# Move the q/k inverse norms of the attention phase from GpSimd to VectorE and reorder the attention schedule on ScalarE, VectorE and GpSimd

A Trainium2 kernel in raw Bass, reviewed for correctness before it was run.

## The reference

~~~python
import numpy as np
import jax
import jax.numpy as jnp
def _softmax(x, axis=-1):
    return jax.nn.softmax(x, axis=axis)
def _gelu(x):
    return jax.nn.gelu(x, approximate=True)
def _silu(x):
    return jax.nn.silu(x)
def _sigmoid(x):
    return jax.nn.sigmoid(x)
def _layernorm(x, axis=-1, eps=1e-05):
    m = jnp.mean(x, axis=axis, keepdims=True)
    v = jnp.var(x, axis=axis, keepdims=True)
    return (x - m) / jnp.sqrt(v + eps)
def _scatter_add(tgt, idx, src, axis=0):
    return tgt.at[idx].add(src)
def _segment_sum(src, seg, n):
    return jax.ops.segment_sum(src, seg, n)
kernel_name = 'mk_macaron_d1_jaxref_r8_d968ab'
def setup_inputs(seed: int=0):
    np.random.seed(seed)
    _w = jnp.asarray
    def _L0_attn_setup():
        import jax, jax.numpy as jnp
        import numpy as np
        D_MODEL = 128
        N_HEADS = 4
        N_KV_HEADS = 2
        HEAD_DIM = D_MODEL // N_HEADS
        N_REP = N_HEADS // N_KV_HEADS
        EPS_RMS = 1e-06
        EPS_NORM = 1e-12
        def _rmsnorm(x, w):
            var = jnp.mean(jnp.square(x), axis=-1, keepdims=True)
            return x * jax.lax.rsqrt(var + EPS_RMS) * w
        def _l2norm(x):
            n = jnp.sqrt(jnp.sum(jnp.square(x), axis=-1, keepdims=True))
            return x / jnp.maximum(n, EPS_NORM)
        key = jax.random.key(seed)
        ks = jax.random.split(key, 8)
        B, L = (2, 512)
        s = 0.02
        return {'x': jax.random.normal(ks[0], (B, L, D_MODEL), dtype=jnp.float32), 'norm_w': jnp.ones((D_MODEL,), dtype=jnp.float32), 'Wq': jax.random.normal(ks[1], (D_MODEL, N_HEADS * HEAD_DIM), dtype=jnp.float32) * s, 'Wk': jax.random.normal(ks[2], (D_MODEL, N_KV_HEADS * HEAD_DIM), dtype=jnp.float32) * s, 'Wv': jax.random.normal(ks[3], (D_MODEL, N_KV_HEADS * HEAD_DIM), dtype=jnp.float32) * s, 'Wo': jax.random.normal(ks[4], (N_HEADS * HEAD_DIM, D_MODEL), dtype=jnp.float32) * s, 'gate': jnp.asarray(0.1, dtype=jnp.float32), 'log_temperature': jnp.asarray(np.log(10.0), dtype=jnp.float32)}
    _L0_attn_in = _L0_attn_setup()
    def _L0_ffn_setup():
        import jax, jax.numpy as jnp
        import numpy as np
        DIM = 128
        HIDDEN = 384
        SCALE = 1.0 / 127.0
        def _dequant(w_int, dtype):
            return w_int.astype(dtype) * jnp.asarray(SCALE, dtype)
        key = jax.random.key(seed)
        k_x, k_g, k_u, k_d = jax.random.split(key, 4)
        x = jax.random.normal(k_x, (4, 256, DIM), dtype=jnp.float32)
        w_gate = jax.random.randint(k_g, (HIDDEN, DIM), -127, 128, dtype=jnp.int32)
        w_up = jax.random.randint(k_u, (HIDDEN, DIM), -127, 128, dtype=jnp.int32)
        w_down = jax.random.randint(k_d, (DIM, HIDDEN), -127, 128, dtype=jnp.int32)
        return {'x': x, 'w_gate': w_gate, 'w_up': w_up, 'w_down': w_down}
    _L0_ffn_in = _L0_ffn_setup()
    _d = {'L0_attn_x': _L0_attn_in['x'], 'L0_attn_norm_w': _L0_attn_in['norm_w'], 'L0_attn_Wq': _L0_attn_in['Wq'], 'L0_attn_Wk': _L0_attn_in['Wk'], 'L0_attn_Wv': _L0_attn_in['Wv'], 'L0_attn_Wo': _L0_attn_in['Wo'], 'L0_attn_gate': _L0_attn_in['gate'], 'L0_attn_log_temperature': _L0_attn_in['log_temperature'], 'L0_ffn_w_gate': _L0_ffn_in['w_gate'], 'L0_ffn_w_up': _L0_ffn_in['w_up'], 'L0_ffn_w_down': _L0_ffn_in['w_down']}
    _x0 = _d['L0_attn_x']
    _d['L0_attn_x'] = jax.random.normal(jax.random.fold_in(jax.random.key(seed), 1), (8, 1024, 128), dtype=_x0.dtype)
    del _x0
    return _d
def reference(L0_attn_x, L0_attn_norm_w, L0_attn_Wq, L0_attn_Wk, L0_attn_Wv, L0_attn_Wo, L0_attn_gate, L0_attn_log_temperature, L0_ffn_w_gate, L0_ffn_w_up, L0_ffn_w_down):
    def _L0_attn_ref(x, norm_w, Wq, Wk, Wv, Wo, gate, log_temperature):
        import jax, jax.numpy as jnp
        import numpy as np
        D_MODEL = 128
        N_HEADS = 4
        N_KV_HEADS = 2
        HEAD_DIM = D_MODEL // N_HEADS
        N_REP = N_HEADS // N_KV_HEADS
        EPS_RMS = 1e-06
        EPS_NORM = 1e-12
        def _rmsnorm(x, w):
            var = jnp.mean(jnp.square(x), axis=-1, keepdims=True)
            return x * jax.lax.rsqrt(var + EPS_RMS) * w
        def _l2norm(x):
            n = jnp.sqrt(jnp.sum(jnp.square(x), axis=-1, keepdims=True))
            return x / jnp.maximum(n, EPS_NORM)
        B, L, D = x.shape
        h = _rmsnorm(x, norm_w)
        q = (h @ Wq).reshape(B, L, N_HEADS, HEAD_DIM).transpose(0, 2, 1, 3)
        k = (h @ Wk).reshape(B, L, N_KV_HEADS, HEAD_DIM).transpose(0, 2, 1, 3)
        v = (h @ Wv).reshape(B, L, N_KV_HEADS, HEAD_DIM).transpose(0, 2, 1, 3)
        if N_REP > 1:
            k = jnp.repeat(k, N_REP, axis=1)
            v = jnp.repeat(v, N_REP, axis=1)
        q = _l2norm(q)
        k = _l2norm(k)
        scale = jnp.exp(log_temperature)
        attn = jnp.einsum('bhqd,bhkd->bhqk', q, k) * scale
        causal = jnp.tril(jnp.ones((L, L), dtype=bool))
        attn = jnp.where(causal, attn, -jnp.inf)
        attn = jax.nn.softmax(attn, axis=-1)
        out = jnp.einsum('bhqk,bhkd->bhqd', attn, v).transpose(0, 2, 1, 3).reshape(B, L, D)
        out = out @ Wo
        return x + gate * out
    def _L0_ffn_ref(x, w_gate, w_up, w_down):
        import jax, jax.numpy as jnp
        import numpy as np
        DIM = 128
        HIDDEN = 384
        SCALE = 1.0 / 127.0
        def _dequant(w_int, dtype):
            return w_int.astype(dtype) * jnp.asarray(SCALE, dtype)
        wg = _dequant(w_gate, x.dtype)
        wu = _dequant(w_up, x.dtype)
        wd = _dequant(w_down, x.dtype)
        gate = jnp.einsum('bsd,hd->bsh', x, wg)
        up = jnp.einsum('bsd,hd->bsh', x, wu)
        h = jax.nn.silu(gate) * up
        return jnp.einsum('bsh,dh->bsd', h, wd)
    x = L0_attn_x
    x = x + 0.5 * _L0_ffn_ref(_layernorm(x, axis=-1), L0_ffn_w_gate, L0_ffn_w_up, L0_ffn_w_down)
    x = x + _L0_attn_ref(_layernorm(x, axis=-1), L0_attn_norm_w, L0_attn_Wq, L0_attn_Wk, L0_attn_Wv, L0_attn_Wo, L0_attn_gate, L0_attn_log_temperature)
    x = x + 0.5 * _L0_ffn_ref(_layernorm(x, axis=-1), L0_ffn_w_gate, L0_ffn_w_up, L0_ffn_w_down)
    return x
_drawn_inputs = setup_inputs
def setup_inputs(seed=0):
    import zlib
    import numpy as np
    out = dict(_drawn_inputs(seed))
    spreads = {'L0_attn_norm_w': (1.0, 0.6)}
    factors = {'L0_attn_Wq': 64.0, 'L0_attn_Wk': 64.0, 'L0_attn_Wv': 64.0, 'L0_attn_Wo': 64.0}
    for name, (base, spread) in spreads.items():
        noise = np.random.default_rng([zlib.crc32(name.encode()), seed]).standard_normal(out[name].shape)
        drawn = base * np.exp(spread * noise) if base else spread * noise
        out[name] = jnp.asarray(drawn.astype(out[name].dtype))
    for name, factor in factors.items():
        out[name] = (out[name] * factor).astype(out[name].dtype)
    return out
~~~

## The kernel before

This version passed the check below.

Parts that the change does not touch are left out, as marked.

~~~python
import concourse.bass as bass
from concourse import mybir
from contextlib import ExitStack
dt = mybir.dt
ALU = mybir.AluOpType
ACT = mybir.ActivationFunctionType
AXX = mybir.AxisListType.X
def macaron_kernel(nc, x, norm_w, wq, wk, wv, wo, gate, log_temp, w_gate, w_up, w_down, out):
    f32, f16, bf16, i32 = dt.float32, dt.float16, dt.bfloat16, dt.int32
    P = 128
    B, L, D = x.shape
    HID = w_gate.shape[0]
    NJ = HID // P
    DQ, DK = wq.shape[1], wk.shape[1]
    HD = 32
    NH, NKV = DQ // HD, DK // HD
    NQK = NH + NKV
    TPC = 4
    CH = TPC * P
    NT = B * L // P
    NC = NT // TPC
    TPB = L // P
    QCS = L // CH
    LN_EPS, RMS_EPS, L2_MIN = 1e-5, 1e-6, 1e-12
    QSCALE = 64.0
    HOT = 32.0
    MASKED = -3e38
# ... lines 28 to 30 left out
    with ctx:
        def sb(name, shape, d=f32):
            return ctx.enter_context(nc.sbuf_tensor(name, shape, d))
        def sem(name):
            return ctx.enter_context(nc.semaphore(name))
        X = sb("X", [P, NT, D])
        ident16 = sb("ident16", [P, P], f16)
        ident32 = sb("ident32", [P, P])
        causal = sb("causal", [P, P], bf16)
        ones32 = sb("ones32", [P, HD])
        eps_ln = sb("eps_ln", [P, TPC])
        eps_rms = sb("eps_rms", [P, TPC])
        one = sb("one", [P, TPC])
        minus = sb("minus", [P, TPC])
        nhalf = sb("nhalf", [P, TPC * NQK])
        w_int = sb("w_int", [P, 3 * NJ, P], i32)
        w_flt = sb("w_flt", [P, 3 * NJ, P])
        w_nat = sb("w_nat", [P, 2, 3 * NJ, P], f16)
        WT = sb("WT", [P, 2, 3 * NJ, P], f16)
        qkvo = sb("qkvo", [P, DQ + 2 * DK + D])
        QKVO = sb("QKVO", [P, 2, DQ + 2 * DK + D], f16)
        NQKV = DQ + 2 * DK
        normw = sb("normw", [P, 1])
        colmax = sb("colmax", [P, 4])
        m4 = sb("m4", [4, 4])
        pw = sb("pw", [P, 4])
        ipw = sb("ipw", [P, 4])
        lomax = sb("lomax", [P, 1])
        lo1 = sb("lo1", [1, 1])
        loflag = sb("loflag", [1, 1], i32)
        hotflag = sb("hotflag", [1, 1], i32)
        k_silu = sb("k_silu", [P, 1])
        k_isilu = sb("k_isilu", [P, 1])
# ... lines 64 to 70 left out
        MV = [sb(f"MV{i}", [P, TPC, 2]) for i in range(2)]
        RS = [sb(f"RS{i}", [P, TPC]) for i in range(2)]
        NM = [sb(f"NM{i}", [P, TPC]) for i in range(2)]
        NB = [sb(f"NB{i}", [P, TPC]) for i in range(2)]
        XN = [sb(f"XN{i}", [P, TPC, P]) for i in range(2)]
        XT = [sb(f"XT{i}", [P, 2, CH], f16) for i in range(2)]
        NW = 1
        WD = sb("WD", [P, NW, P])
        SG = sb("SG", [P, NJ, CH])
        H = [sb(f"H{i}", [P, NJ, CH]) for i in range(2)]
        HH = [sb(f"HH{i}", [P, NJ - NW, CH], f16) for i in range(2)]
        HL = [sb(f"HL{i}", [P, NJ - NW, CH], f16) for i in range(2)]
        AMV = [sb(f"AMV{i}", [P, TPC, 2]) for i in range(2)]
        AN = [sb(f"AN{i}", [P, TPC, P]) for i in range(2)]
        AS = [sb(f"AS{i}", [P, 2, TPC, P], f16) for i in range(2)]
        rv = [sb(f"rv{i}", [P, TPC]) for i in range(2)]
        RMS = [sb(f"RMS{i}", [P, TPC]) for i in range(2)]
        A1 = [sb(f"A1{i}", [P, TPC]) for i in range(2)]
        B1 = [sb(f"B1{i}", [P, TPC]) for i in range(2)]
        SQ = sb("SQ", [P, TPC, NQK * HD])
        SS = [sb(f"SS{i}", [P, TPC, NQK]) for i in range(2)]
        R = [sb(f"R{i}", [P, TPC, NQK]) for i in range(2)]
        QN = [sb(f"QN{i}", [P, TPC, NQK, HD]) for i in range(2)]
        ST = [sb(f"ST{i}", [P, NQK, TPC, 4, HD], f16) for i in range(2)]
        QKT = [sb(f"QKT{i}", [P, QCS, NQK, CH], f16) for i in range(2)]
        V = [sb(f"V{i}", [P, TPB, NQKV]) for i in range(2)]
        PT = [sb(f"PT{i}", [P, NH, CH]) for i in range(2)]
        PVS = sb("PVS", [P, 2, CH])
        RD = sb("RD", [P, CH])
        MX = sb("MX", [P, 2, TPC, NH])
        MN = sb("MN", [P, TPC, NH])
        bridge = sb("bridge", [P, 1])
        ON = sb("ON", [P, CH])
        OH = sb("OH", [P, CH], f16)
        OL = sb("OL", [P, CH], f16)
        ps = ctx.enter_context(nc.psum_tensor("ps", [P, 8, CH], f32))
        bank = [ps[:, 2 * i:2 * i + 2, :] for i in range(4)]
        G, U = ps[:, 0:NJ, :], ps[:, NJ:2 * NJ, :]
        XP = bank[3][:, 0, :]
        DN = bank[3][:, 1, :].rearrange("p (t d) -> p t d", t=TPC)
        SCORES = bank[0:2]
        PVD = bank[2][:, :, :]
        MB = [bank[3][:, i, :] for i in range(2)]
        w_bank = [bank[2][:, 0, :], bank[2][:, 1, :], bank[0][:, 1, :]]
        s_xin = [sem(f"s_xin{i}") for i in range(2)]
        (s_w, s_wo_in, s_one, s_wready, s_wprep, s_wt, s_wpe, s_kact, s_const) = [sem("s_" + n) for n in (
            "w", "wo_in", "one", "wready", "wprep", "wt", "wpe", "kact", "const")]
        (s_stat, s_rstd, s_xn, s_xp, s_xh, s_xl, s_gate, s_up, s_silu, s_h, s_hh, s_hl, s_dn,
         s_res, s_out, s_wd) = [sem("s_" + n) for n in (
            "stat", "rstd", "xn", "xp", "xh", "xl", "gate", "up", "silu", "h", "hh", "hl", "dn",
            "res", "out", "wd")]
        (a_stat, a_rstd, a_coef, a_xn, a_y, a_xh, a_xl, a_sq, a_ss, a_r, a_qn, a_hi, a_h2, a_lo, a_full,
         a_free, a_cp, a_s, a_exp, a_pv, a_pvc, a_rd, a_on, a_oh, a_ol, a_mx) = [sem("a_" + n) for n in (
            "stat", "rstd", "coef", "xn", "y", "xh", "xl", "sq", "ss", "r", "qn", "hi", "h2", "lo",
            "full", "free", "cp", "s", "exp", "pv", "pvc", "rd", "on", "oh", "ol", "mx")]
        d_x, d_t, d_u = [[sem(f"{n}{i}") for i in range(2)] for n in ("d_x", "d_t", "d_u")]
        block = ctx.enter_context(nc.Block())
        def drive(eng, step, n, head, tail):
            for i in range(head):
                step(i, i)
            with eng.Fori(0, (n - head - tail) // 2) as it:
                for u in range(2):
                    step(head + u, it * 2 + (head + u))
            for i in range(n - tail, n):
                step(i, i)
        def pipeline(eng, ops, early=(), after={}):
            lo, hi = min(o for o, _ in ops), max(o for o, _ in ops)
            first = 2 - lo
            first += (NC - hi - first) % 2
            def step(k, c):
                for off, op in ops:
                    if 0 <= k + off < NC and (op, k + off) not in early:
                        op(k + off, c + off)
            for i in range(-hi, first):
                step(i, i)
            with eng.Fori(0, (NC - hi - first) // 2) as it:
                for u in range(2):
                    step(first + u, it * 2 + (first + u))
            for i in range(NC - hi, NC - lo):
                step(i, i)
                if i in after:
                    after[i]()
        def tiles(c):
            return X[:, bass.ds(c * TPC, TPC), :] if not isinstance(c, int) else \
                X[:, c * TPC:(c + 1) * TPC, :]
        def tile(c, t):
            if isinstance(c, int):
                return X[:, c * TPC + t, :]
            return X[:, bass.ds(c * TPC + t, 1), :].rearrange("p t d -> p (t d)")
        def ffn_dve(e, ph, when, after={}):
            def stats(k, c):
                if ph == 0:
                    e.wait_ge(s_xin[k % 2], (c - k % 2) * 8 + 16)
# ... lines 164 to 182 left out
            def hidden(k, c):
# ... lines 184 to 188 left out
                e.scalar_tensor_tensor(H[k % 2][:, :, :], SG[:, :, :], k_isilu[:, 0:1], U,
                                       ALU.mult, ALU.mult).then_inc(s_h, 1)
            def residual(k, c):
                e.wait_ge(s_dn, c + NC * ph + 1)
                e.scalar_tensor_tensor(tiles(c), DN, k_ffn[:, 0:1], tiles(c),
                                       ALU.mult, ALU.add).then_inc(s_res, 1)
            stages = (stats, sums_there, aggregate)
            early = [[(op, 0) for op in stages], [(op, 1) for op in stages]]
# ... lines 197 to 206 left out
        def ffn_pool(e, ph, when, after={}):
            def rstd(k, c):
                g = c + NC * ph
                e.wait_ge(s_stat, 2 * g + 2)
# ... lines 211 to 232 left out
        def ffn_act(e, ph, when, after={}):
            def normalise(k, c):
                g = c + NC * ph
                e.wait_ge(s_rstd, 4 * g + 4)
# ... lines 237 to 241 left out
                i.then_inc(s_xn, 1)
            def x_hi(k, c):
                g = c + NC * ph
                e.wait_ge(s_xp, g + 1)
# ... lines 246 to 258 left out
            if when == 0:
                for op, c in early:
                    op(c, c)
                return
            pipeline(e, [(0, silu), (2, x_hi), (3, normalise), (0, h_hi)], early, after)
        def ffn_pe(e, ph, low, when=1):
            def x_t(k, c):
# ... lines 266 to 290 left out
            def down(k, c):
                g = c + NC * ph
                e.wait_ge(s_hl, g + 1)
                if k >= 1 or ph:
                    e.wait_ge(s_res, g)
                if ph == 0 and k == 0:
                    e.wait_ge(s_wd, 1)
                passes = [(hp, wp, j) for hp, wp in [(0, 0), (1, 0)] + [(0, 1)] * low
                          for j in range(NW, NJ)]
                for a, (hp, wp, j) in enumerate(passes):
                    for t in range(TPC):
                        e.matmul(DN[:, t, :],
                                 (HH, HL)[hp][k % 2][:, j - NW, t * P:(t + 1) * P],
                                 WT[:, wp, 2 * NJ + j, :], start=a == 0 and t == 0,
                                 stop=False, skip_group_check=True)
                for j in range(NW):
                    for t in range(TPC):
                        i = e.matmul(DN[:, t, :], H[k % 2][:, j, t * P:(t + 1) * P], WD[:, j, :],
                                     start=False, stop=j == NW - 1, skip_group_check=True)
                i.then_inc(s_dn, 1)
            early = [(x_t, 0)]
            if when == 0:
                x_t(0, 0)
                return
            pipeline(e, [(1, gate_), (-1, down), (1, up), (3, x_t)], early)
        groups = [(qc, i) for qc in range(QCS) for i in range(TPC * (qc + 1))]
        NG = len(groups)
        G0 = TPC
        USES = {1: [("qkv", 0, 0), ("qkv", 0, 1)], 2: [("qkv", 1, 0), ("qkv", 1, 1)],
                3: [("wo", 1)], 8: [("rows", 0), ("wo", 0)], 11: [("rows", 1)]}
        MOVED = {1: [], 2: [], 3: USES[1], 4: USES[2]}
        FIRST = [("qkv", h, c) for h in range(2) for c in range(2)] + [("rows", 0)]
        LATE = [("rows", 1)]
        def row_uses(half):
            return [("m", half, h, t, kb) for h in range(NH) for t in range(TPC)
                    for kb in range(half + 1)]
        def bank_uses(shift):
            def planned(us):
                return [v for u in us
                        for v in ([u] if u[0] != "rows" else row_uses(u[1]) if shift else [])]
            def uses_in(k, g):
                us = MOVED.get(g, USES.get(g, [])) if k == 0 else USES.get(g, [])
                return planned([u for u in us if not (u[0] != "wo" and k == B - 1)
                                and not (u == ("wo", 1) and k == 0)])
            seq = [(None, u) for u in planned(FIRST) + planned(LATE)] + \
                  [(k, u) for k in range(B) for g in range(NG) for u in uses_in(k, g)] + \
                  [(B, ("wo", 1))]
            reads = {a_cp: 0, a_free: 0}
            USE = {}
            for n, (k, u) in enumerate(seq):
                s = a_cp if u[0] == "qkv" else a_free
                reads[s] += 1
                USE[k, u] = (n, s, reads[s])
            in_batch = [u for g in range(NG) for u in uses_in(1, g)]
            PER = {a_cp: sum(u[0] == "qkv" for u in in_batch),
                   a_free: sum(u[0] != "qkv" for u in in_batch), a_full: len(in_batch)}
            def at_batch(s, k, b, v):
                return v if k is None or isinstance(b, int) else v + (b - k) * PER[s]
            def await_full(e, k, b, u):
                n = USE[k, u][0]
                e.wait_ge(a_full, at_batch(a_full, k, b, n + 1))
                return MB[n % 2]
            def await_read(e, k, b, u):
# ... lines 354 to 359 left out
        def att_pe(e, shift):
            uses_in, _, await_read, seq, USE = bank_uses(shift)
            def scores(k, b, g, hp):
                qc, i = groups[g]
                n = width(g)
                G = b * NG + g
                if k * NG + g >= 1:
                    e.wait_ge(a_exp, 2 * G + hp - 1)
                if hp == 0 and i == 0:
                    e.wait_ge((d_u if shift else d_t)[qc], b * 16 + 16)
                diag = i >= TPC * qc
                for h in range(2):
                    o = SCORES[hp][:, h, 0:n]
                    i_ = e.matmul(o, QKT[k % 2][:, i // TPC, NH + hp, i % TPC * P:(i % TPC + 1) * P],
                                  QKT[k % 2][:, qc, 2 * hp + h, CH - n:CH], start=True, stop=True)
                if diag:
                    for h in range(2):
                        i_ = e.matmul(SCORES[hp][:, h, 0:P], ident16[:, :], causal[:, :], start=False,
                                      stop=True, skip_group_check=True)
                i_.then_inc(a_s, 1)
            def weigh(k, b, g):
                qc, i = groups[g]
                n = width(g)
                G = b * NG + g
# ... lines 384 to 399 left out
            def use(k, b, u):
# ... lines 401 to 429 left out
                else:
                    e.wait_ge(a_ol, rb * 2 + u[1] + 1)
                    for t in range(TPC):
                        for a, (o_, wp) in enumerate([(OH, 0), (OL, 0), (OH, 1)]):
                            i_ = e.matmul(MB[q][:, t * P:(t + 1) * P], o_[:, t * P:(t + 1) * P],
                                          QKVO[:, wp, NQKV:], start=a == 0, stop=a == 2)
                i_.then_inc(a_full, 1)
            first = [u for k, u in seq if k is None and u[:2] != ("m", 1)]
            late = [u for k, u in seq if k is None and u not in first]
# ... lines 439 to 459 left out
        def att_act(e, shift, first=None):
            _, await_full, await_read, _, _ = bank_uses(shift)
            def exps(k, b, g):
                n = width(g)
                G = b * NG + g
                for hp in range(2):
# ... lines 466 to 468 left out
                    e.activation(PT[g % 2][:, 2 * hp:2 * hp + 2, 0:n], SCORES[hp][:, :, 0:n], ACT.Exp,
                                 scale=k_exp[:, 0:1]).then_inc(a_exp, 1)
            def x_hi(m, half):
                e.wait_ge(a_xn, m + 1)
                if m is not half:
                    e.wait_ge(d_x[half], (m - half) * 8)
                e.activation(AS[half][:, 0, :, :], AN[half][:, :, :], ACT.Copy).then_inc(a_xh, 1)
            def qkv_out(kk, m, k, b, half):
                for c in range(2):
                    src = await_full(e, k, b, ("qkv", half, c))
                    t0 = half * TPC + 2 * c
                    e.activation(V[kk % 2][:, t0:t0 + 2, :], src.rearrange("p (t n) -> p t n", t=2),
                                 ACT.Copy).then_inc(a_cp, 1)
                await_read(e, k, b, ("qkv", half, 1))
                t0 = half * TPC
                if not (isinstance(m, int) and m < 1):
                    e.wait_ge(a_ss, 2 * m - 1)
                e.activation(SQ[:, :, :], V[kk % 2][:, t0:t0 + TPC, 0:DQ + DK], ACT.Square)\
                    .then_inc(a_sq, 1)
            def stack_hi(m, half):
                e.wait_ge(a_qn, m + 1)
                if not (isinstance(m, int) and m < 2):
                    e.wait_ge((d_u if shift else d_t)[half], (m - half) * 8)
                e.activation(ST[half][:, :, :, 0, :].rearrange("p h t d -> p t h d"),
                             QN[half][:, :, :, :], ACT.Copy).then_inc(a_hi, 1)
            def o_hi(m):
                e.wait_ge(a_on, m + 1)
                e.activation(OH[:, :], ON[:, :], ACT.Copy).then_inc(a_oh, 1)
            def pv_out(m, G, first=False):
                e.wait_ge(a_pv, G)
                if not first:
                    e.wait_ge(a_on, m)
                for i in range(2):
                    e.activation(PVS[:, i, :], PVD[:, i, :], ACT.Copy).then_inc(a_pvc, 1)
            if first is not None:
                x_hi(first[1], first[1])
                return
            for half in range(2):
                qkv_out(0, half, None, None, half)
            stack_hi(0, 0)
            exps(0, 0, 0)
            stack_hi(1, 1)
            def step(k, b):
                m0 = 2 * (b + 1)
                for g in range(NG):
                    if g == 0 and k >= 1:
                        pv_out(b * 2 - 1, b * NG)
                    if g == G0:
                        pv_out(b * 2, b * NG + G0, k == 0)
                    if g + 1 < NG:
                        exps(k, b, g + 1)
                    elif k + 1 < B:
                        exps(k + 1, b + 1, 0)
                    if g == 2 and k >= 1:
                        o_hi(b * 2 - 1)
                    if g == 6:
                        o_hi(b * 2)
                    if k + 1 < B:
                        if k == 0 and g == 1:
                            for half in range(2):
                                x_hi(2 + half, half)
                        g_ = g - 2 if k == 0 else g
                        if g_ in (1, 2):
                            qkv_out(k + 1, m0 + (g_ == 2), k, b, int(g_ == 2))
                        if g in (5, 7):
                            stack_hi(m0 + (g == 7), int(g == 7))
                    if k + 2 < B and g in (9, 10):
                        x_hi(m0 + 2 + (g == 10), int(g == 10))
            drive(e, step, B, 1, 3)
            pv_out(B * 2 - 1, B * NG)
            ffn_act(e, 1, 0)
            o_hi(B * 2 - 1)
        def att_pool(e, first=None):
            def rstds(m, half):
                e.wait_ge(a_stat, 2 * m + 2)
                if not (isinstance(m, int) and m < 2):
                    e.wait_ge(a_y, m - 1)
                e.tensor_tensor(rv[half][:, :], AMV[half][:, :, 1], eps_ln[:, :], ALU.add).then_inc(a_coef, 1)
                e.wait_ge(a_coef, 5 * m + 1)
                e.tensor_tensor(RMS[half][:, :], rv[half][:, :], eps_rms[:, :], ALU.mult).then_inc(a_coef, 1)
                e.wait_ge(a_coef, 5 * m + 2)
                e.tensor_tensor(RMS[half][:, :], RMS[half][:, :], AMV[half][:, :, 1], ALU.add)
                e.tensor_tensor(rv[half][:, :], rv[half][:, :], nhalf[:, 0:TPC], ALU.pow).then_inc(a_coef, 1)
                e.wait_ge(a_coef, 5 * m + 3)
                e.tensor_tensor(RMS[half][:, :], RMS[half][:, :], nhalf[:, 0:TPC], ALU.pow).then_inc(a_rstd, 1)
                e.tensor_tensor(A1[half][:, :], rv[half][:, :], one[:, :], ALU.add).then_inc(a_coef, 1)
                e.tensor_tensor(B1[half][:, :], rv[half][:, :], AMV[half][:, :, 0], ALU.mult).then_inc(a_coef, 1)
            def x_lo(m, half):
                e.wait_ge(a_xh, m + 1)
                e.tensor_tensor(AS[half][:, 1, :, :], AN[half][:, :, :], AS[half][:, 0, :, :],
                                ALU.subtract).then_inc(a_xl, 1)
            def norms(m, half):
                e.wait_ge(a_ss, 2 * m + 2)
                if not (isinstance(m, int) and m < 2):
                    e.wait_ge(a_qn, m - 1)
                e.tensor_tensor(R[half][:, :, :], SS[half][:, :, :],
                                nhalf[:, :].rearrange("p (t h) -> p t h", t=TPC), ALU.pow)\
                    .then_inc(a_r, 1)
            def stack_lo(m, half):
                e.wait_ge(a_hi, m + 1)
                qn = QN[half].rearrange("p t h d -> p h t d")
                e.tensor_tensor(ST[half][:, 0:NH, :, 2, :], qn[:, 0:NH, :, :],
                                ST[half][:, 0:NH, :, 0, :], ALU.subtract)
                e.tensor_tensor(ST[half][:, NH:NQK, :, 1, :], qn[:, NH:NQK, :, :],
                                ST[half][:, NH:NQK, :, 0, :], ALU.subtract).then_inc(a_lo, 1)
            def o_lo(m):
                e.wait_ge(a_oh, m + 1)
                e.tensor_tensor(OL[:, :], ON[:, :], OH[:, :], ALU.subtract).then_inc(a_ol, 1)
            if first is not None:
                {"rstds": rstds, "x_lo": x_lo}[first[0]](first[1], first[1])
                return
            norms(0, 0)
            stack_lo(0, 0)
            norms(1, 1)
            rstds(2, 0)
            stack_lo(1, 1)
            rstds(3, 1)
            x_lo(2, 0)
            x_lo(3, 1)
            def step(k, b):
                m0 = 2 * (b + 1)
                nxt = k + 1 < B
                if k >= 1:
                    o_lo(b * 2 - 1)
                if nxt:
                    norms(m0, 0)
                    norms(m0 + 1, 1)
                    stack_lo(m0, 0)
                o_lo(b * 2)
                if k + 2 < B:
                    rstds(m0 + 2, 0)
                if nxt:
                    stack_lo(m0 + 1, 1)
                if k + 2 < B:
                    rstds(m0 + 3, 1)
                    x_lo(m0 + 2, 0)
                    x_lo(m0 + 3, 1)
            drive(e, step, B, 1, 3)
            ffn_pool(e, 1, 0)
            o_lo(B * 2 - 1)
        def att_dve(e, shift, first=None):
            _, await_full, await_read, _, _ = bank_uses(shift)
            def stats(m, c, half):
                if not (isinstance(m, int) and m < 2):
                    e.wait_ge(a_coef, 5 * m - 5)
                if not (isinstance(m, int) and m < 1):
                    e.wait_ge(a_stat, 2 * m)
                for t in range(TPC):
                    i = e.bn_stats(bns[:, t, :], tile(c, t))
                i.then_inc(a_stat, 1)
                e.wait_ge(a_stat, 2 * m + 1)
                e.memset(bridge[:, :], 0.0)
                for t in range(TPC):
                    i = e.bn_aggr(AMV[half][:, t, :], bns[:, t, :])
                i.then_inc(a_stat, 1)
            def normalise(m, c, half):
                e.wait_ge(a_rstd, m + 1)
                if not (isinstance(m, int) and m < 2):
                    e.wait_ge(a_xl, m - 1)
                for t in range(TPC):
                    i = e.tensor_scalar(AN[half][:, t, :], tile(c, t), AMV[half][:, t, 0:1],
                                        RMS[half][:, t:t + 1], ALU.subtract, ALU.mult)
                i.then_inc(a_xn, 1)
            def add_norm(m, c, half):
                e.wait_ge(a_coef, 5 * m + 5)
                e.wait_ge(a_xn, m + 1)
                for t in range(TPC):
                    i = e.tensor_scalar(tile(c, t), tile(c, t), A1[half][:, t:t + 1], B1[half][:, t:t + 1],
                                        ALU.mult, ALU.subtract)
                i.then_inc(a_y, 1)
            def sums(m, half):
                e.wait_ge(a_sq, m + 1)
                if not (isinstance(m, int) and m < 2):
                    e.wait_ge(a_r, m - 1)
                e.tensor_reduce(SS[half][:, :, :], SQ[:, :, :].rearrange("p t (h d) -> p t h d", d=HD),
                                AXX, ALU.add).then_inc(a_ss, 1)
                e.wait_ge(a_ss, 2 * m + 1)
                e.tensor_scalar(SS[half][:, :, :], SS[half][:, :, :], 1.0 / (QSCALE * QSCALE), k_lim[:, 0:1],
                                ALU.mult, ALU.max).then_inc(a_ss, 1)
            def unit(kk, m, half):
                e.wait_ge(a_r, m + 1)
                if not (isinstance(m, int) and m < 2):
                    e.wait_ge(a_lo, m - 1)
                t0 = half * TPC
                e.tensor_tensor(
                    QN[half][:, :, :, :],
                    V[kk % 2][:, t0:t0 + TPC, 0:DQ + DK].rearrange("p t (h d) -> p t h d", d=HD),
                    R[half][:, :, :].unsqueeze(3).to_broadcast([P, TPC, NQK, HD]), ALU.mult)\
                    .then_inc(a_qn, 1)
            def stack_hi2(m, half):
                e.wait_ge(a_hi, m + 1)
                if shift:
                    e.memset(ST[half][:, 0:NH, :, 3, 0:2], 0.0)
                e.tensor_copy(ST[half][:, 0:NH, :, 1, :], ST[half][:, 0:NH, :, 0, :])
                e.tensor_copy(ST[half][:, NH:NQK, :, 2, :], ST[half][:, NH:NQK, :, 0, :]).then_inc(a_h2, 1)
            def rows(m, k, b, half):
                if not shift:
                    return
                for _, h, t, kb in [u[1:] for u in row_uses(half)]:
                    src = await_full(e, k, b, ("m", half, h, t, kb))
                    e.tensor_reduce(MX[:, kb, t, h:h + 1], src[:, 0:CH if kb < half else (t + 1) * P],
                                    AXX, ALU.max).then_inc(a_free, 1)
                await_read(e, k, b, ("m", half, NH - 1, TPC - 1, half))
# ... lines 672 to 674 left out
                st = [ST[half][:, 0:NH, :, 3, i].rearrange("p h t -> p t h") for i in range(2)]
                e.tensor_scalar(st[0], MN[:, :, :], -1.0, None, ALU.mult).then_inc(a_mx, 1)
                e.wait_ge(a_mx, 3 * m + 2)
                e.scalar_tensor_tensor(st[1], MN[:, :, :], -1.0, st[0], ALU.mult, ALU.subtract)\
                    .then_inc(a_mx, 1)
            def o_norm(m, first=False):
                e.wait_ge(a_pvc, 2 * m + 2)
                if not first:
                    e.wait_ge(a_ol, m)
                e.reciprocal(RD[:, :], PVS[:, 1, :]).then_inc(a_rd, 1)
                e.wait_ge(a_rd, m + 1)
                e.tensor_tensor(ON[:, :], PVS[:, 0, :], RD[:, :], ALU.mult).then_inc(a_on, 1)
            def wo_out(k, b, u, c):
                src = await_full(e, k, b, u).rearrange("p (t d) -> p t d", t=TPC)
                e.scalar_tensor_tensor(tiles(c), src, k_wo[:, 0:1], tiles(c), ALU.mult, ALU.add)\
                    .then_inc(a_free, 1)
            if first is not None:
                {"stats": stats, "normalise": normalise, "add_norm": add_norm}[first[0]](
                    first[1], first[1], first[1])
                return
            sums(0, 0)
            sums(1, 1)
            stats(2, 2, 0)
            stats(3, 3, 1)
            for half in range(2):
                unit(0, half, half)
                stack_hi2(half, half)
                rows(half, None, None, half)
            for half in range(2):
                normalise(2 + half, 2 + half, half)
            for half in range(2):
                add_norm(2 + half, 2 + half, half)
            def step(k, b):
                m0 = (b + 1) * 2
                nxt = k + 1 < B
                if k >= 1:
                    o_norm(b * 2 - 1)
                if nxt:
                    sums(m0, 0)
                    sums(m0 + 1, 1)
                if k >= 1:
                    wo_out(k, b, ("wo", 1), b * 2 - 1)
                if nxt:
                    unit(k + 1, m0, 0)
                o_norm(b * 2, k == 0)
                if nxt:
                    stack_hi2(m0, 0)
                    if k + 2 < B:
                        stats(m0 + 2, m0 + 2, 0)
                    unit(k + 1, m0 + 1, 1)
                    if k + 2 < B:
                        stats(m0 + 3, m0 + 3, 1)
                    stack_hi2(m0 + 1, 1)
                    rows(m0, k, b, 0)
                    if k + 2 < B:
                        normalise(m0 + 2, m0 + 2, 0)
                if not nxt:
                    ffn_dve(e, 1, 0)
                wo_out(k, b, ("wo", 0), b * 2)
                if k + 2 < B:
                    normalise(m0 + 3, m0 + 3, 1)
                if nxt:
                    rows(m0 + 1, k, b, 1)
                if k + 2 < B:
                    add_norm(m0 + 2, m0 + 2, 0)
                    add_norm(m0 + 3, m0 + 3, 1)
            drive(e, step, B, 1, 3)
            o_norm(B * 2 - 1)
            wo_out(B, B, ("wo", 1), B * 2 - 1)
        def by_heat(e, att):
            hot = e.value_load(hotflag[0:1, 0:1], min_val=0, max_val=1)
            with e.If(hot > 0):
                att(e, True)
            with e.Else():
                att(e, False)
        def turn(e, shift):
            def x(m):
                e.wait_ge(a_xl, m + 1)
                if m >= 2:
                    e.wait_ge(a_cp, 2 * m - 2)
                e.dma_start(XT[m % 2].rearrange("p s (t n) -> p (s t) n", n=P),
                            AS[m % 2].rearrange("p s t n -> p (s t) n"), transpose=True)\
                    .then_inc(d_x[m % 2], 16)
            def stack(m, heads, done):
                e.dma_start(QKT[m // QCS % 2][:, m % 2, 0:heads, :].rearrange("p h (t n) -> p (h t) n", n=P),
                            ST[m % 2][:, 0:heads, :, :, :].rearrange("p h t s d -> p (h t) (s d)"),
                            transpose=True).then_inc(done, 16)
            def qk(m):
                e.wait_ge(a_lo, m + 1)
                e.wait_ge(a_h2, m + 1)
                if m // QCS >= 2:
                    e.wait_ge(a_exp, (m // QCS - 1) * 2 * NG)
                stack(m, NQK, d_t[m % 2])
                if shift:
                    e.wait_ge(a_mx, 3 * m + 3)
# ... lines 770 to 800 left out
        def _(e):
# ... lines 802 to 822 left out
            e.tensor_tensor(WD[:, :, :], WT[:, 0, 2 * NJ:2 * NJ + NW, :], WT[:, 1, 2 * NJ:2 * NJ + NW, :],
                            ALU.add).then_inc(s_wd, 1)
            ffn_pool(e, 0, 1, {NC - 3: lambda: att_pool(e, ("rstds", 0)),
                               NC - 2: lambda: att_pool(e, ("rstds", 1)),
# ... lines 827 to 830 left out
        def _(e):
# ... lines 832 to 842 left out
            for r in range(3):
                e.wait_ge(s_wpe, 3 + r)
                lo, hi = 8 * r, min(8 * r + 8, 6 * NJ)
                src = w_bank[r].bitcast(f16).rearrange("p (j n) -> p j n", n=P)
                e.activation(w16[:, lo:hi, :], src[:, 0:hi - lo, :], ACT.Copy).then_inc(s_wt, 1)
            e.wait_ge(s_wready, 1)
            ffn_act(e, 0, 1, {NC - 1: lambda: [att_act(e, False, ("x_hi", h)) for h in range(2)]})
# ... lines 850 to 853 left out
        def _(e):
# ... lines 855 to 874 left out
            link(e.tensor_scalar(m4[:, 2:3].bitcast(i32), m4[:, 1:2].bitcast(i32), 0x7f800000, None,
                                 ALU.bitwise_and))
            e.tensor_scalar(m4[:, 3:4], m4[:, 2:3], 2.0, None, ALU.mult).then_inc(s_wprep, 1)
            ffn_dve(e, 0, 0.5)
            e.wait_ge(s_wpe, 2)
# ... lines 880 to 890 left out
            e.tensor_reduce(lomax[:, :], w_nat[:, 1, :, :].rearrange("p a b -> p (a b)"), AXX,
                            ALU.max, apply_absolute_value=True).then_inc(s_wprep, 1)
            link(e.tensor_scalar(k_silu[:, :], pw[:, 0:1], 1.0 / 127.0, None, ALU.mult))
            link(e.reciprocal(k_isilu[:, :], k_silu[:, :]))
# ... lines 895 to 922 left out
        def _(e):
            e.wait_ge(s_const, 2)
            e.wait_ge(s_wprep, 1)
            e.matmul(bank[0][0:4, 0, 0:P], colmax[:, :], ident32[:, :], is_transpose=True,
                     start=True, stop=True).then_inc(s_wpe, 1)
            e.wait_ge(s_wprep, 2)
            e.matmul(bank[1][:, 0, 0:4], m4[:, 3:4].to_broadcast([4, P]), ident32[0:4, 0:4],
                     start=True, stop=True).then_inc(s_wpe, 1)
            e.wait_ge(s_wprep, 3)
            blocks = [(s, j) for s in range(2) for j in range(3 * NJ)]
# ... lines 933 to 938 left out
            e.matmul(bank[1][0:1, 1, 0:P], lomax[:, :], ident32[:, :], is_transpose=True,
                     start=True, stop=True).then_inc(s_wpe, 1)
            ffn_pe(e, 0, 0, 0)
            e.wait_ge(s_wt, 3)
# ... lines 943 to 955 left out
_INS = ["L0_attn_x", "L0_attn_norm_w", "L0_attn_Wq", "L0_attn_Wk", "L0_attn_Wv", "L0_attn_Wo",
        "L0_attn_gate", "L0_attn_log_temperature", "L0_ffn_w_gate", "L0_ffn_w_up", "L0_ffn_w_down"]
def kernel(**inputs):
# ... lines 959 to 963 left out
    for name in _INS:
# ... lines 965 to 968 left out
        args.append(nc.dram_tensor(f"in_{name}", a.shape, mybir.dt.from_np(a.dtype),
                                   kind="ExternalInput").ap())
    shape = arrays["in_L0_attn_x"].shape
    args.append(nc.dram_tensor("result", shape, mybir.dt.float32, kind="ExternalOutput").ap())
# ... lines 973 to 976 left out
~~~

## The change

The q/k L2 norms no longer use `ALU.pow` on GpSimd. VectorE now computes 1/sqrt for both halves of a batch at once, from a bit-pattern seed and three Newton steps counted by a new semaphore `a_inv`. With that round trip gone, the qkv products move one group earlier, at g = 0 and 1. VectorE and GpSimd then take statistics, `rstds`, `unit` and the stack pieces in an order meant to bring the next batch's q/k to the transposes sooner. `nhalf` shrinks to the width that `rstds` still needs.

~~~diff
--- before.py
+++ after.py
@@ -41,9 +41,9 @@
         eps_ln = sb("eps_ln", [P, TPC])
         eps_rms = sb("eps_rms", [P, TPC])
         one = sb("one", [P, TPC])
         minus = sb("minus", [P, TPC])
-        nhalf = sb("nhalf", [P, TPC * NQK])
+        nhalf = sb("nhalf", [P, TPC])
         w_int = sb("w_int", [P, 3 * NJ, P], i32)
         w_flt = sb("w_flt", [P, 3 * NJ, P])
         w_nat = sb("w_nat", [P, 2, 3 * NJ, P], f16)
         WT = sb("WT", [P, 2, 3 * NJ, P], f16)
@@ -87,10 +87,13 @@
         RMS = [sb(f"RMS{i}", [P, TPC]) for i in range(2)]
         A1 = [sb(f"A1{i}", [P, TPC]) for i in range(2)]
         B1 = [sb(f"B1{i}", [P, TPC]) for i in range(2)]
         SQ = sb("SQ", [P, TPC, NQK * HD])
-        SS = [sb(f"SS{i}", [P, TPC, NQK]) for i in range(2)]
-        R = [sb(f"R{i}", [P, TPC, NQK]) for i in range(2)]
+        SS2 = sb("SS", [P, 2, TPC, NQK])
+        R2 = sb("R", [P, 2, TPC, NQK])
+        RT = sb("RT", [P, 2, TPC, NQK])
+        SS = [SS2[:, i, :, :] for i in range(2)]
+        R = [R2[:, i, :, :] for i in range(2)]
         QN = [sb(f"QN{i}", [P, TPC, NQK, HD]) for i in range(2)]
         ST = [sb(f"ST{i}", [P, NQK, TPC, 4, HD], f16) for i in range(2)]
         QKT = [sb(f"QKT{i}", [P, QCS, NQK, CH], f16) for i in range(2)]
         V = [sb(f"V{i}", [P, TPB, NQKV]) for i in range(2)]
@@ -118,11 +121,11 @@
         (s_stat, s_rstd, s_xn, s_xp, s_xh, s_xl, s_gate, s_up, s_silu, s_h, s_hh, s_hl, s_dn,
          s_res, s_out, s_wd) = [sem("s_" + n) for n in (
             "stat", "rstd", "xn", "xp", "xh", "xl", "gate", "up", "silu", "h", "hh", "hl", "dn",
             "res", "out", "wd")]
-        (a_stat, a_rstd, a_coef, a_xn, a_y, a_xh, a_xl, a_sq, a_ss, a_r, a_qn, a_hi, a_h2, a_lo, a_full,
+        (a_stat, a_rstd, a_coef, a_xn, a_y, a_xh, a_xl, a_sq, a_ss, a_inv, a_qn, a_hi, a_h2, a_lo, a_full,
          a_free, a_cp, a_s, a_exp, a_pv, a_pvc, a_rd, a_on, a_oh, a_ol, a_mx) = [sem("a_" + n) for n in (
-            "stat", "rstd", "coef", "xn", "y", "xh", "xl", "sq", "ss", "r", "qn", "hi", "h2", "lo",
+            "stat", "rstd", "coef", "xn", "y", "xh", "xl", "sq", "ss", "inv", "qn", "hi", "h2", "lo",
             "full", "free", "cp", "s", "exp", "pv", "pvc", "rd", "on", "oh", "ol", "mx")]
         d_x, d_t, d_u = [[sem(f"{n}{i}") for i in range(2)] for n in ("d_x", "d_t", "d_u")]
         block = ctx.enter_context(nc.Block())
         def drive(eng, step, n, head, tail):
@@ -315,11 +318,11 @@
             pipeline(e, [(1, gate_), (-1, down), (1, up), (3, x_t)], early)
         groups = [(qc, i) for qc in range(QCS) for i in range(TPC * (qc + 1))]
         NG = len(groups)
         G0 = TPC
-        USES = {1: [("qkv", 0, 0), ("qkv", 0, 1)], 2: [("qkv", 1, 0), ("qkv", 1, 1)],
+        USES = {0: [("qkv", 0, 0), ("qkv", 0, 1)], 1: [("qkv", 1, 0), ("qkv", 1, 1)],
                 3: [("wo", 1)], 8: [("rows", 0), ("wo", 0)], 11: [("rows", 1)]}
-        MOVED = {1: [], 2: [], 3: USES[1], 4: USES[2]}
+        MOVED = {0: [], 1: [], 3: USES[0], 4: USES[1]}
         FIRST = [("qkv", h, c) for h in range(2) for c in range(2)] + [("rows", 0)]
         LATE = [("rows", 1)]
         def row_uses(half):
             return [("m", half, h, t, kb) for h in range(NH) for t in range(TPC)
@@ -526,15 +529,15 @@
                     if k + 1 < B:
                         if k == 0 and g == 1:
                             for half in range(2):
                                 x_hi(2 + half, half)
-                        g_ = g - 2 if k == 0 else g
-                        if g_ in (1, 2):
-                            qkv_out(k + 1, m0 + (g_ == 2), k, b, int(g_ == 2))
-                        if g in (5, 7):
-                            stack_hi(m0 + (g == 7), int(g == 7))
-                    if k + 2 < B and g in (9, 10):
-                        x_hi(m0 + 2 + (g == 10), int(g == 10))
+                        g_ = g - 3 if k == 0 else g
+                        if g_ in (0, 1):
+                            qkv_out(k + 1, m0 + g_, k, b, g_)
+                        if g in (5, 6):
+                            stack_hi(m0 + (g == 6), int(g == 6))
+                    if k + 2 < B and g in (8, 9):
+                        x_hi(m0 + 2 + (g == 9), int(g == 9))
             drive(e, step, B, 1, 3)
             pv_out(B * 2 - 1, B * NG)
             ffn_act(e, 1, 0)
             o_hi(B * 2 - 1)
@@ -556,15 +559,8 @@
             def x_lo(m, half):
                 e.wait_ge(a_xh, m + 1)
                 e.tensor_tensor(AS[half][:, 1, :, :], AN[half][:, :, :], AS[half][:, 0, :, :],
                                 ALU.subtract).then_inc(a_xl, 1)
-            def norms(m, half):
-                e.wait_ge(a_ss, 2 * m + 2)
-                if not (isinstance(m, int) and m < 2):
-                    e.wait_ge(a_qn, m - 1)
-                e.tensor_tensor(R[half][:, :, :], SS[half][:, :, :],
-                                nhalf[:, :].rearrange("p (t h) -> p t h", t=TPC), ALU.pow)\
-                    .then_inc(a_r, 1)
             def stack_lo(m, half):
                 e.wait_ge(a_hi, m + 1)
                 qn = QN[half].rearrange("p t h d -> p h t d")
                 e.tensor_tensor(ST[half][:, 0:NH, :, 2, :], qn[:, 0:NH, :, :],
@@ -576,32 +572,29 @@
                 e.tensor_tensor(OL[:, :], ON[:, :], OH[:, :], ALU.subtract).then_inc(a_ol, 1)
             if first is not None:
                 {"rstds": rstds, "x_lo": x_lo}[first[0]](first[1], first[1])
                 return
-            norms(0, 0)
+            rstds(2, 0)
             stack_lo(0, 0)
-            norms(1, 1)
-            rstds(2, 0)
+            rstds(3, 1)
             stack_lo(1, 1)
-            rstds(3, 1)
             x_lo(2, 0)
             x_lo(3, 1)
             def step(k, b):
                 m0 = 2 * (b + 1)
                 nxt = k + 1 < B
+                later = k + 2 < B
+                if later:
+                    rstds(m0 + 2, 0)
                 if k >= 1:
                     o_lo(b * 2 - 1)
+                if later:
+                    rstds(m0 + 3, 1)
                 if nxt:
-                    norms(m0, 0)
-                    norms(m0 + 1, 1)
                     stack_lo(m0, 0)
+                    stack_lo(m0 + 1, 1)
                 o_lo(b * 2)
-                if k + 2 < B:
-                    rstds(m0 + 2, 0)
-                if nxt:
-                    stack_lo(m0 + 1, 1)
-                if k + 2 < B:
-                    rstds(m0 + 3, 1)
+                if later:
                     x_lo(m0 + 2, 0)
                     x_lo(m0 + 3, 1)
             drive(e, step, B, 1, 3)
             ffn_pool(e, 1, 0)
@@ -637,17 +630,30 @@
                                         ALU.mult, ALU.subtract)
                 i.then_inc(a_y, 1)
             def sums(m, half):
                 e.wait_ge(a_sq, m + 1)
-                if not (isinstance(m, int) and m < 2):
-                    e.wait_ge(a_r, m - 1)
                 e.tensor_reduce(SS[half][:, :, :], SQ[:, :, :].rearrange("p t (h d) -> p t h d", d=HD),
                                 AXX, ALU.add).then_inc(a_ss, 1)
                 e.wait_ge(a_ss, 2 * m + 1)
                 e.tensor_scalar(SS[half][:, :, :], SS[half][:, :, :], 1.0 / (QSCALE * QSCALE), k_lim[:, 0:1],
                                 ALU.mult, ALU.max).then_inc(a_ss, 1)
-            def unit(kk, m, half):
-                e.wait_ge(a_r, m + 1)
+            def norms(b):
+                n = 10 * b
+                e.wait_ge(a_ss, 4 * b + 4)
+                e.tensor_scalar(R2[:, :, :, :].bitcast(i32), SS2[:, :, :, :].bitcast(i32), -0.5,
+                                float(0x5f3759df), ALU.mult, ALU.add).then_inc(a_inv, 1)
+                for r in range(3):
+                    e.wait_ge(a_inv, n + 3 * r + 1)
+                    e.scalar_tensor_tensor(RT[:, :, :, :], R2[:, :, :, :], -0.5, SS2[:, :, :, :],
+                                           ALU.mult, ALU.mult).then_inc(a_inv, 1)
+                    e.wait_ge(a_inv, n + 3 * r + 2)
+                    e.tensor_tensor(RT[:, :, :, :], RT[:, :, :, :], R2[:, :, :, :], ALU.mult)\
+                        .then_inc(a_inv, 1)
+                    e.wait_ge(a_inv, n + 3 * r + 3)
+                    e.scalar_tensor_tensor(R2[:, :, :, :], RT[:, :, :, :], 1.5, R2[:, :, :, :],
+                                           ALU.add, ALU.mult).then_inc(a_inv, 1)
+            def unit(kk, b, m, half):
+                e.wait_ge(a_inv, 10 * b + 10)
                 if not (isinstance(m, int) and m < 2):
                     e.wait_ge(a_lo, m - 1)
                 t0 = half * TPC
                 e.tensor_tensor(
@@ -693,52 +699,59 @@
                     first[1], first[1], first[1])
                 return
             sums(0, 0)
             sums(1, 1)
+            norms(0)
+            for half in range(2):
+                unit(0, 0, half, half)
+                stack_hi2(half, half)
             stats(2, 2, 0)
             stats(3, 3, 1)
             for half in range(2):
-                unit(0, half, half)
-                stack_hi2(half, half)
                 rows(half, None, None, half)
             for half in range(2):
                 normalise(2 + half, 2 + half, half)
             for half in range(2):
                 add_norm(2 + half, 2 + half, half)
             def step(k, b):
                 m0 = (b + 1) * 2
                 nxt = k + 1 < B
+                later = k + 2 < B
+                if later:
+                    stats(m0 + 2, m0 + 2, 0)
                 if k >= 1:
                     o_norm(b * 2 - 1)
+                if later:
+                    stats(m0 + 3, m0 + 3, 1)
                 if nxt:
                     sums(m0, 0)
                     sums(m0 + 1, 1)
+                    norms(b + 1)
                 if k >= 1:
                     wo_out(k, b, ("wo", 1), b * 2 - 1)
                 if nxt:
-                    unit(k + 1, m0, 0)
-                o_norm(b * 2, k == 0)
+                    unit(k + 1, b + 1, m0, 0)
+                    unit(k + 1, b + 1, m0 + 1, 1)
+                if k == 0:
+                    o_norm(b * 2, True)
                 if nxt:
                     stack_hi2(m0, 0)
-                    if k + 2 < B:
-                        stats(m0 + 2, m0 + 2, 0)
-                    unit(k + 1, m0 + 1, 1)
-                    if k + 2 < B:
-                        stats(m0 + 3, m0 + 3, 1)
                     stack_hi2(m0 + 1, 1)
+                if k >= 1:
+                    o_norm(b * 2)
+                if later:
+                    normalise(m0 + 2, m0 + 2, 0)
+                    normalise(m0 + 3, m0 + 3, 1)
+                if nxt:
                     rows(m0, k, b, 0)
-                    if k + 2 < B:
-                        normalise(m0 + 2, m0 + 2, 0)
                 if not nxt:
                     ffn_dve(e, 1, 0)
                 wo_out(k, b, ("wo", 0), b * 2)
-                if k + 2 < B:
-                    normalise(m0 + 3, m0 + 3, 1)
+                if later:
+                    add_norm(m0 + 2, m0 + 2, 0)
+                    add_norm(m0 + 3, m0 + 3, 1)
                 if nxt:
                     rows(m0 + 1, k, b, 1)
-                if k + 2 < B:
-                    add_norm(m0 + 2, m0 + 2, 0)
-                    add_norm(m0 + 3, m0 + 3, 1)
             drive(e, step, B, 1, 3)
             o_norm(B * 2 - 1)
             wo_out(B, B, ("wo", 1), B * 2 - 1)
         def by_heat(e, att):
~~~

## The check

The check is the build for the chip, then a run in the instruction-level simulator with its race detector on. The run must end, and the outputs must be finite and agree with the reference within bounds. The ways it can end:

A. it passes
B. a data race: two accesses to the same memory (SBUF, PSUM or DRAM) that nothing orders, a PSUM bank conflict among them
C. a semaphore race: a wait that different increments can meet, or an increment or clear that is not ordered with a wait and can change what the wait sees
D. deadlock or hang: instructions wait on each other for ever, whether the build finds the cycle, the simulator stops, or the run times out
E. NaN or inf turns up in an output or on the way
F. wrong values: finite, but they differ from the reference by more than the check allows
G. a read of memory that was never written or still holds another tile's data, or an access out of bounds
H. the build refuses the kernel: no space, an operand or instruction that the hardware rules do not allow, or a check of the builder such as low-precision accumulation
I. the chip stops the program with an error

## The review, before the run

**Prologue order across engines (highest risk).** The calls before `drive` were reordered on GpSimd and VectorE, while the ScalarE prologue is untouched. Cold path, counting semaphores:

- GpSimd now starts with `rstds(2, 0)` and only then `stack_lo(0, 0)`. `rstds` opens with `e.wait_ge(a_stat, 2 * m + 2)`, so it needs a_stat >= 6. The early `stats` of m = 0 and 1 give 4, so `stats(2, 2, 0)` must run first.
- VectorE now runs `sums`, `sums`, `norms(0)`, `unit(0)`, `stack_hi2(0)`, `unit(1)`, `stack_hi2(1)`, and only then `stats(2, 2, 0)`. `stack_hi2(1, 1)` waits for `a_hi` >= 2.
- ScalarE runs `stack_hi(0, 0)`, `exps(0, 0, 0)`, `stack_hi(1, 1)`. The second `a_hi` increment therefore comes after `exps(0, 0, 0)`, which needs the first scores.
- PE's first `scores` waits on `(d_u if shift else d_t)[qc]` >= 16. That is the transpose issued by `qk(0)`.
- `qk(0)` waits for `a_lo` >= 1, which only `stack_lo(0, 0)` gives. It sits behind `rstds(2, 0)` on GpSimd.

The chain closes: `rstds(2)` → `stats(2)` → `stack_hi2(1)` → `stack_hi(1)` → `exps(0,0,0)` → scores → `qk(0)` → `stack_lo(0)` → `rstds(2)`. Each link is an in-order queue position or a visible wait. The one unseen link is the score wait in `exps`, and it must be there because `exps` reads what PE writes.

At the stall a_stat = 4, a_hi = 1, a_lo = 0 and a_h2 = 1. The old order had no cycle: VectorE took `stats(2)` and `stats(3)` before any `unit`, and GpSimd did `stack_lo(0, 0)` before `rstds(2, 0)`. The hot branch has the same cycle.

**Steady state.** Inside `step` the same inversion does not occur. `stats(m0 + 2)` leads on VectorE and `rstds(m0 + 2)` leads on GpSimd. Its `a_y` and `a_coef` needs come from the previous trip. `qkv_out` at g = 0, 1 follows `pv_out(b * 2 - 1, ...)`, so V is not overwritten while PE still reads it.

**`a_inv` counts.** `norms` gives 1 + 3·3 = 10 increments. Its waits run n+1 to n+9, and `unit` waits for `10 * b + 10`. `a_ss` reaches 4 per batch, matching `4 * b + 4`. Safe.

**SS2, R2, RT.** Every read-after-write in `norms` has a wait. The next seed's overwrite of R2 comes after `unit`, ordered through `a_qn`, ScalarE's `stack_hi`, `a_hi` and `stack_hi2`. SS2 is last read at n+8, and the wait on n+8 precedes later `sums`. Safe.

**PSUM bank sequence.** `USES` {0, 1} and `MOVED` {3, 4} match `g_ = g - 3 if k == 0 else g`. A cold batch has six uses in the order qkv×4, wo1, wo0, and the reads follow that order. Safe.

**Numerics.** VectorE's fp32 arithmetic on the int32 bits rounds the seed by tens of ulps only. Starting from about 3.4% error, the steps give about 2e-3, 5e-6, then fp32 rounding. `k_lim` keeps the input positive. Safe.

**Shapes and space.** The new 4-D views are contiguous. SS and R slices are access patterns indexed like the existing `DN`. RT adds 192 bytes per partition and `nhalf` gives back 80. `rstds` uses only `nhalf[:, 0:TPC]`. A refusal of three free dims in `scalar_tensor_tensor` is possible but unlikely, since they merge to one.

**Least trusted place:** the GpSimd prologue `rstds(2, 0)` before `stack_lo(0, 0)`, together with VectorE's `stats(2, 2, 0)` after `stack_hi2(1, 1)`.

Chances: A 3%, B 1%, C 1%, D 91%, E 0.5%, F 1%, G 0.5%, H 2%, I 0%.

Forecast: D.

## The result

The version deadlocked.

~~~text
DeadlockException: Deadlock detected!
simulate(): machine quiescent with 47 timeline(s) still parked — deadlock:
  core 0 I-10459: parked on DeviceAcquire { device: Engine { engine: PE, component: WAIT_STAGE }, role: OTHER, parts: DeviceParts { mask: 65535, mode: 0 } }
  core 0 I-10459: parked on SemWait { wait: SyncWait { sync_type: semaphore, id: 155, ant_name: Some("d_t0"), wait_mode: sem_ge_imm, wait_value: Some(16), wait_reg: None }, receive_overhead_ns: 29 }
  core 0 I-10460: parked on DeviceAcquire { device: Engine { engine: PE, component: WAIT_STAGE }, role: OTHER, parts: DeviceParts { mask: 65535, mode: 0 } }
  core 0 I-10461: parked on DeviceAcquire { device: Engine { engine: PE, component: WAIT_STAGE }, role: OTHER, parts: DeviceParts { mask: 65535, mode: 0 } }
  core 0 I-10462: parked on DeviceAcquire { device: Engine { engine: PE, component: WAIT_STAGE }, role: OTHER, parts: DeviceParts { mask: 65535, mode: 0 } }
  core 0 I-10463: parked on DeviceAcquire { device: Engine { engine: PE, component: WAIT_STAGE }, role: OTHER, parts: DeviceParts { mask: 65535, mode: 0 } }
  core 0 I-10464: parked on DeviceAcquire { device: Engine { engine: PE, component: WAIT_STAGE }, role: OTHER, parts: DeviceParts { mask: 65535, mode: 0 } }
  core 0 I-10465: parked on DeviceAcquire { device: Engine { engine: PE, component: WAIT_STAGE }, role: OTHER, parts: DeviceParts { mask: 65535, mode: 0 } }
  core 0 I-10466: parked on DeviceAcquire { device: Engine { engine: PE, component: WAIT_STAGE }, role: OTHER, parts: DeviceParts { mask: 65535, mode: 0 } }
  core 0 I-10478: parked on DeviceAcquire { device: Engine { engine: PE, component: ISSUE_QUEUE }, role: OTHER, parts: DeviceParts { mask: 65535, mode: 0 } }
  core 0 I-10478: 
~~~

## The repair

A later version passed the same check. Against the failing version:

~~~diff
--- before.py
+++ after.py
@@ -503,34 +503,34 @@
                     e.wait_ge(a_on, m)
                 for i in range(2):
                     e.activation(PVS[:, i, :], PVD[:, i, :], ACT.Copy).then_inc(a_pvc, 1)
             if first is not None:
                 x_hi(first[1], first[1])
                 return
             for half in range(2):
                 qkv_out(0, half, None, None, half)
             stack_hi(0, 0)
+            stack_hi(1, 1)
             exps(0, 0, 0)
-            stack_hi(1, 1)
             def step(k, b):
                 m0 = 2 * (b + 1)
                 for g in range(NG):
                     if g == 0 and k >= 1:
                         pv_out(b * 2 - 1, b * NG)
                     if g == G0:
                         pv_out(b * 2, b * NG + G0, k == 0)
                     if g + 1 < NG:
                         exps(k, b, g + 1)
                     elif k + 1 < B:
                         exps(k + 1, b + 1, 0)
                     if g == 2 and k >= 1:
                         o_hi(b * 2 - 1)
-                    if g == 6:
+                    if g == 7:
                         o_hi(b * 2)
                     if k + 1 < B:
                         if k == 0 and g == 1:
                             for half in range(2):
                                 x_hi(2 + half, half)
                         g_ = g - 3 if k == 0 else g
                         if g_ in (0, 1):
                             qkv_out(k + 1, m0 + g_, k, b, g_)
                         if g in (5, 6):
@@ -567,22 +567,22 @@
                                 ST[half][:, 0:NH, :, 0, :], ALU.subtract)
                 e.tensor_tensor(ST[half][:, NH:NQK, :, 1, :], qn[:, NH:NQK, :, :],
                                 ST[half][:, NH:NQK, :, 0, :], ALU.subtract).then_inc(a_lo, 1)
             def o_lo(m):
                 e.wait_ge(a_oh, m + 1)
                 e.tensor_tensor(OL[:, :], ON[:, :], OH[:, :], ALU.subtract).then_inc(a_ol, 1)
             if first is not None:
                 {"rstds": rstds, "x_lo": x_lo}[first[0]](first[1], first[1])
                 return
+            stack_lo(0, 0)
+            stack_lo(1, 1)
             rstds(2, 0)
-            stack_lo(0, 0)
             rstds(3, 1)
-            stack_lo(1, 1)
             x_lo(2, 0)
             x_lo(3, 1)
             def step(k, b):
                 m0 = 2 * (b + 1)
                 nxt = k + 1 < B
                 later = k + 2 < B
                 if later:
                     rstds(m0 + 2, 0)
                 if k >= 1:
~~~

## Which parts matter

Each of these was run through the same check:

- only the part of the repair at lines 512 to 513 (from `exps(0, 0, 0)`) of the failing version: deadlocked, as before
- only the part of the repair at lines 527 to 527 (from `if g == 6:`) of the failing version: deadlocked, as before
- only the part of the repair at lines 576 to 579 (from `rstds(2, 0)`) of the failing version: deadlocked, as before
- the repair without its part at lines 512 to 513 (from `exps(0, 0, 0)`) of the failing version: passed the check
- the repair without its part at lines 527 to 527 (from `if g == 6:`) of the failing version: deadlocked, as before
- the repair without its part at lines 576 to 579 (from `rstds(2, 0)`) of the failing version: passed the check

## Why

There are two independent deadlocks. The tool message belongs to the first.

**Prologue cycle.** The order on each engine in the failing version is:
- ScalarE: `stack_hi(0, 0)`, `exps(0, 0, 0)`, `stack_hi(1, 1)`.
- VectorE: `unit` and `stack_hi2` for half 0, then for half 1, then `stats(2, 2, 0)`.
- GpSimd: `rstds(2, 0)`, then `stack_lo(0, 0)`.

GpSimd's `rstds(2, 0)` waits for `a_stat` >= 6, and the last increments come from `stats(2, 2, 0)`. That call stands behind `stack_hi2(1, 1)`, which waits for `a_hi` >= 2 from `stack_hi(1, 1)`. On ScalarE that stands behind `exps(0, 0, 0)`, which needs PE's first scores. PE waits for the transpose of `qk(0)`, and `qk(0)` waits for `a_lo` >= 1 from `stack_lo(0, 0)`, which is behind `rstds(2, 0)`.

The message shows PE parked on `d_t0` >= 16. With `b * 16 + 16` that is batch 0. The other PE entries shown are occupancy of PE's wait stage and issue queue.

**Cycle inside `step`, from k = 1.**
- ScalarE at g = 6 has `o_hi(b * 2)` first and `stack_hi(m0 + 1, 1)` after it.
- VectorE has `stack_hi2(m0 + 1, 1)` first and, for `k >= 1`, `o_norm(b * 2)` after it.

With b = 1 and m0 = 4, `o_hi(2)` waits for `a_on` >= 3 from `o_norm(2)`. VectorE cannot reach that call, because `stack_hi2(5, 1)` waits for `a_hi` >= 6 from `stack_hi(5, 1)`, behind `o_hi(2)`. At k = 0 the cycle is absent, since `o_norm(b * 2, True)` precedes the stacking. The change made this cycle by moving `o_norm` behind both `stack_hi2` calls. ScalarE's order is not new: before the change `o_hi(b * 2)` at g = 6 already came ahead of the second `stack_hi`, then at g = 7.

**The repair.** `if g == 7:` puts `o_hi(b * 2)` behind `stack_hi(m0 + 1, 1)`. The repair without it deadlocked, so this repair needs it. Alone it also deadlocked, because the prologue cycle remains.

The prologue cycle is cut by either of the other two parts. Moving `stack_hi(1, 1)` before `exps(0, 0, 0)` frees VectorE to reach `stats(2, 2, 0)`. Moving `stack_lo` before `rstds(2, 0)` frees `qk(0)`. Leaving out either one passed, so in these runs each makes the other redundant. All three parts only reorder work: no wait was removed, and with the whole repair the run ended and passed.

The runs do not show that the ScalarE part can be dropped in general. In the hot branch `qk(0)` also waits for `a_mx` >= 3, produced by `rows(0, ...)`, which on VectorE now stands behind `stack_hi2(1, 1)`. If the first scores wait on `d_u[0]` filled after that, `exps(0, 0, 0)` before `stack_hi(1, 1)` closes a cycle there even with `stack_lo` first. This is read from the code, not run. The passes without that part suggest that the check takes the cold branch.

The Newton steps, the `a_inv` counts, `USES` and the shrunken `nhalf` survive the repair untouched and have no part in the stall.

Not settled: the message is cut off, so the parked ScalarE, VectorE and GpSimd instructions are not seen. No message is shown for the run without the `g == 7` part, so the second cycle rests on the code and that run's outcome. `turn` is partly left out.

## On a chip

Yes: ScalarE, VectorE and GpSimd run their queues in order, PE's matmuls stay in program order, and these waits can never be met, so the kernel would hang and end in an execution timeout. This rests on the code and on the Trainium skill's "Debugging Trainium Hangs", which lists an unsatisfiable set of semaphore waits among the causes of kernel hangs; no chip run is shown.

## The review in hindsight

The forecast was right. The deciding step was to write the prologue as one in-order list per engine and follow `a_stat`, `a_hi`, `a_lo` and the score wait round until the chain closed at `rstds(2, 0)`. The parked `d_t0` >= 16 on PE is the link it predicted, and the runs of parts confirm that cutting either side opens the chain.

One real flaw: "Inside `step` the same inversion does not occur." It checked `stats` against `rstds` and the V reuse, but did not pair ScalarE's order at g = 6 with VectorE's. The code had it: `if g == 6:` / `o_hi(b * 2)` stands before `if g in (5, 6):` / `stack_hi(...)`, while VectorE runs `stack_hi2(m0 + 1, 1)` before `if k >= 1:` / `o_norm(b * 2)`. With k = 1 that is two waits facing each other, and the repair without the `g == 7` part still deadlocked. An engineer who fixed only the prologue on this review would have met the second hang.

"The hot branch has the same cycle" holds as read, but missed that `rows(0, ...)` now also lies behind `stack_hi2(1, 1)` there (not run).

## What to carry to other kernels

When a change reorders calls on in-order engines with hand-written semaphores, list each engine's order side by side and follow each chain of waits across engines and DMA queues until it ends or closes, in the prologue and in each variant of the loop body. Do not stop at the first cycle: here curing only the prologue still deadlocked, because a second cycle began at k = 1. Check the trips with special cases separately, since k = 0 was free of the cycle that later trips had. A part of a repair that the check shows to be redundant may still matter on a branch the check may not take.
